# A change to a kernel

A Trainium2 kernel in raw Bass. Each change is traced through the code before it is run; then its result is given, and at the end why.

## The inputs

The reference program's inputs, by name, type and shape:

~~~text
L0_attn_x: float32 [2, 1024, 512]
L0_attn_W_in: float32 [512, 512]
L0_attn_W_out: float32 [512, 512]
L0_attn_log_A: float32 [32, 16]
L0_attn_W_dt: float32 [32, 512]
L0_attn_b_dt: float32 [32]
L0_ffn_w1: float32 [1365, 512]
L0_ffn_w3: float32 [1365, 512]
L0_ffn_w2: float32 [512, 1365]
L1_attn_q_kernel: float32 [16, 512, 128]
L1_attn_kv_kernel: float32 [2, 8, 512, 128]
L1_attn_out_kernel: float32 [16, 128, 512]
L1_attn_q_norm_scale: float32 [128]
L1_attn_k_norm_scale: float32 [128]
L1_ffn_router_weight: float32 [8, 512]
L1_ffn_gate_up_proj: float32 [8, 704, 512]
L1_ffn_down_proj: float32 [8, 512, 352]
L1_ffn_sh_gate_w: float32 [1408, 512]
L1_ffn_sh_up_w: float32 [1408, 512]
L1_ffn_sh_down_w: float32 [512, 1408]
L1_ffn_shared_gate_w: float32 [1, 512]
~~~

## The kernel

This version passes the check below. Parts that the changes do not touch are left out, as marked.

~~~python
from contextlib import ExitStack
import concourse.bass as bass
from concourse import mybir
F32 = mybir.dt.float32
F32R = mybir.dt.float32r
ALU = mybir.AluOpType
ACT = mybir.ActivationFunctionType
AX = mybir.AxisListType
P = 128
D = 512
KD = D // P
TOK = 2048
SEQ = 1024
BLK = 512
NB = TOK // BLK
TPB = BLK // P
NT = TOK // P
LN_EPS = 1e-5
class Sems:
    def __init__(self, nc, ctx, prefix):
        self.nc, self.prefix, self.made = nc, prefix, {}
        ctx.callback(self.clear)
# ... lines 23 to 26 left out
    def clear(self):
# ... lines 28 to 36 stand in the diff
        self.st, self.mv, self.ve, self.r, self.sh = sb("st", 6), sb("mv", 2), sb("ve", 1), sb("r", 1), sb("sh", 1)
        self.st2, self.mv2, self.ve2, self.r2 = sb("st2", 6), sb("mv2", 2), sb("ve2", 1), sb("r2", 1)
        self.nhalf = sb("nhalf", 1)
    def sem(self, n):
        return self.s(f"{self.name}_{n}")
    def yt(self, b, t):
        return self.y[:, TPB * b + t, :]
    def xb(self, b):
        return self.x[:, TPB * (b % self.slots):TPB * (b % self.slots) + TPB, :]
    def x_load(self, sp, b):
# ... lines 47 to 50 left out
        sp.dma_start(self.xb(b), self.x_src[BLK * b:BLK * (b + 1), :].rearrange("(t p) d -> p t d", p=P)) \
            .then_inc(self.sem(f"x_loaded{b % self.slots}"), 16)
    def x_store(self, sp, b):
# ... lines 54 to 137 stand in the diff
    return mm
HEADS = 32
FFN1_CHUNKS = 11
def recurrence_phase(nc, io, keep):
    xT_hi, xT_lo, y, ident = keep["xT_hi"], keep["xT_lo"], keep["y"], keep["ident"]
    with ExitStack() as ctx:
        s = Sems(nc, ctx, "rec")
        sb = lambda n, shape, dt=F32: ctx.enter_context(nc.sbuf_tensor("rec_" + n, shape, dt))
        ps = lambda n, shape: ctx.enter_context(nc.psum_tensor("rec_" + n, shape, F32))
# ... lines 147 to 158 left out
        x = sb("x", [P, TPB, D])
# ... lines 160 to 171 stand in the diff
            def x_in(b):
# ... lines 173 to 189 left out
            for b in range(NB):
                for _k in range(3 if b < NB - 1 else FFN1_CHUNKS - 9):
# ... lines 192 to 197 left out
                    sp.dma_start(absw[:, n % 2, 2, :], io["ffn_d"][n]).then_inc(s(f"absw{n % 2}"), 16)
                    n += 1
# ... lines 200 to 221 stand in the diff
                dve.wait_ge(s(f"x_in{b}"), 16)
                pre.x_stats(dve, b)
# ... lines 224 to 231 left out
            def scan(b, c):
                dve.wait_ge(s("xp"), KD * b + c + 1)
                dve.wait_ge(s("a"), KD * b + c + 1)
                if b % (SEQ // BLK) and c == 0:
                    dve.wait_ge(s("carry"), b)
                dve.tensor_tensor_scan(xp(b, c), a[:, c, :], xp(b, c),
                                       carry[:, c:c + 1] if b % (SEQ // BLK) else 0.0, ALU.mult, ALU.add) \
                    .then_inc(s("ys"), 1)
# ... lines 240 to 263 left out
                              wdt_hi[:, :, 0:HEADS].bitcast(F32), ALU.subtract).then_inc(s("wz_lo"), 1)
# ... lines 265 to 274 stand in the diff
                split_ys(b, (0, 1))
# ... lines 276 to 305 stand in the diff
            def abs_sums():
                n = chunk[0]
                if n == FFN1_CHUNKS:
                    return
                chunk[0] += 1
                act.wait_ge(s(f"absw{n % 2}"), 32 * (n // 2 + 1))
                for w in range(3):
                    act.activation(absw[:, n % 2, w, :], absw[:, n % 2, w, :], ACT.Abs,
                                   accum_out=keep["abs_sum"][:, w, n:n + 1]).then_inc(s("abs_sum"), 1)
# ... lines 315 to 348 left out
            def y_out(b, tiles):
                for t in tiles:
                    n = TPB * b + t
                    act.wait_ge(s("ps_out"), n + 1)
                    act.activation(y[:, n, :], ps_out[:, n % 2, :], ACT.Copy).then_inc(s("y_out"), 1)
# ... lines 354 to 379 left out
            for b in range(NB):
                for c in range(KD):
                    act.wait_ge(s("ys"), KD * b + c + 1)
                    if b >= 1 and c == 0:
                        act.wait_ge(s("ps_out"), TPB * b)
# ... lines 385 to 413 stand in the diff
                q = KD * b + c
                if c == 0:
                    pe.wait_ge(pre.sem("xT_lo"), TPB * (b + 1))
# ... lines 417 to 420 left out
                bb, cc = slice(BLK * b, BLK * (b + 1)), slice(P * c, P * (c + 1))
# ... lines 422 to 426 left out
                pe.wait_ge(pre.sem("xT_lo"), TPB * (b + 1))
# ... lines 428 to 443 left out
            def out_product(b, tiles):
                for t in tiles:
                    n = TPB * b + t
                    if t == 0:
                        pe.wait_ge(s("ys_lo"), KD * (b + 1))
                        pe.wait_ge(s("wout_lo"), 1)
                    if n >= 2:
                        pe.wait_ge(s("y_out"), n - 1)
                    tt = slice(P * t, P * (t + 1))
                    passes(pe, ps_out[:, n % 2, :], [(l[:, c, tt], r[:, c, :]) for c in range(KD) for l, r in
                                                     ((ys_hi, wout_hi), (ys_hi, wout_lo), (ys_lo, wout_hi))]) \
                        .then_inc(s("ps_out"), 1)
# ... lines 456 to 464 left out
            for c in range(KD):
                mm = pe.transpose(ps_dt[:, HEADS * c:HEADS * (c + 1)], lnexp[:, P * c:P * (c + 1)],
# ... lines 467 to 475 left out
            dt_product(1)
# ... lines 477 to 495 stand in the diff
GRAN = 32
CPG = 3
class Swiglu:
    def __init__(self, nc, ctx, s, name, io_gu, io_d, n_chunks, ternary, keep, x_src, x_dst, last_phase):
# ... lines 500 to 506 stand in the diff
        self.raw_gu, self.raw_d = sb("raw_gu", [P, CPG, 2 * D]), sb("raw_d", [P, CPG, D])
# ... lines 508 to 515 left out
        self.h_hi, self.h_lo = sb("h_hi", [P, CPG, BLK], F32R), sb("h_lo", [P, CPG, BLK], F32R)
# ... lines 517 to 526 stand in the diff
            with eng.Fori(1, self.groups - 1) as g:
                body(g, False, False)
        else:
            for g in range(1, self.groups - 1):
# ... lines 531 to 547 stand in the diff
            sp.wait_ge(self.s("h"), CPG * n - CPG)
        src = self.io_coef
# ... lines 550 to 554 left out
    def sp_program(self, sp):
# ... lines 556 to 565 stand in the diff
            for b in range(NB):
                if not self.ternary:
                    if b + 1 < NB:
                        self.load_coef(sp, g, b + 1)
# ... lines 570 to 602 stand in the diff
        dve.tensor_tensor(self.wd_lo[:, 0:size, :], self.raw_d[:, 0:size, :],
                          self.wd_hi[:, 0:size, :].bitcast(F32), ALU.subtract).then_inc(self.s("wd_split"), 1)
    def tern_op(self, dve, dst, src, w, tern_no, done):
        th, nth = self.scale[:, w:w + 1], self.scale[:, 3 + w:4 + w]
        tmp = self.tern[:, D * (tern_no % 2):D * (tern_no % 2) + D]
        dve.tensor_scalar(tmp, src, nth, -1.0, ALU.is_ge, ALU.add).then_inc(self.s("tern"), 1)
        dve.wait_ge(self.s("tern"), tern_no)
# ... lines 610 to 621 stand in the diff
    def gu_products(self, pe, g, b, c, first):
        s, q = self.s, self.qn(g, b, c)
# ... lines 624 to 630 stand in the diff
        for w, out, done in ((0, self.ps_g, "gate"), (1, self.ps_u, "up")):
# ... lines 632 to 637 left out
            passes(pe, out[:, slot, :], terms).then_inc(s(done), 1)
    def d_products(self, pe, g, b, size):
# ... lines 640 to 647 stand in the diff
                pe.wait_ge(s("acc"), m - 1)
            tt = slice(P * t, P * (t + 1))
            terms = []
            for c in range(size):
                terms += [(self.h_hi[:, c, tt], self.wd_hi[:, c, :]), (self.h_lo[:, c, tt], self.wd_hi[:, c, :])]
                if not self.ternary:
                    terms.append((self.h_hi[:, c, tt], self.wd_lo[:, c, :]))
            passes(pe, self.ps_d[:, t % 2, :], terms).then_inc(s("down"), 1)
# ... lines 656 to 662 stand in the diff
                    self.gu_products(pe, g, b, 1, first)
# ... lines 664 to 666 left out
                self.gu_products(pe, g, b, 0, first)
# ... lines 668 to 674 stand in the diff
                if last and not self.last_phase and b >= 2:
                    self.norm.turn(pe, b - 2, ident, (2, 3))
# ... lines 677 to 685 stand in the diff
        slot = q % 2 if isinstance(g, int) else (CPG * b + c) % 2
# ... lines 687 to 691 left out
    def split_hi(self, act, g, b, c, size):
        s, q, n = self.s, self.qn(g, b, c), NB * g + b
        slot = q % 2 if isinstance(g, int) else (CPG * b + c) % 2
        act.wait_ge(s("ps_read" if self.ternary else "h"), q + 1)
        if not (isinstance(n, int) and n < 1):
            act.wait_ge(s("down"), TPB * n)
        act.activation(self.h_hi[:, c, :], self.h[:, slot, :], ACT.Copy).then_inc(s("h_hi"), 1)
# ... lines 699 to 711 stand in the diff
                            nm.hi(act, b - 2, (0, 1))
# ... lines 713 to 721 left out
                    if b == NB - 1 and not last and not self.ternary:
# ... lines 723 to 734 stand in the diff
        dve.wait_ge(s("silu"), q + 1)
        dve.wait_ge(s("up"), q + 1)
# ... lines 737 to 744 left out
    def split_lo(self, dve, g, b, c):
        s, q = self.s, self.qn(g, b, c)
        slot = q % 2 if isinstance(g, int) else (CPG * b + c) % 2
# ... lines 748 to 756 stand in the diff
                dve.tensor_copy(yt, self.ps_d[:, t % 2, :]).then_inc(s("acc"), 1)
            else:
                dve.tensor_tensor(yt, self.ps_d[:, t % 2, :], yt, ALU.add).then_inc(s("acc"), 1)
# ... lines 760 to 772 stand in the diff
                            if last and norms and b >= 2:
# ... lines 774 to 779 left out
                        if last and norms and b >= 2:
                            nm.lo(dve, b - 2, (0, 1))
# ... lines 782 to 788 stand in the diff
                        if c == 1 and last and b >= 1:
# ... lines 790 to 792 left out
                        if c == size - 1 and last and norms and b >= 1:
# ... lines 794 to 829 stand in the diff
                        nm.y_rstd(pool, b - 1)
                    if not self.ternary:
# ... lines 832 to 836 left out
                        pool.tensor_tensor(self.h[:, slot, :], self.h[:, slot, :], self.coef[:, b % 2, c, :],
                                           ALU.mult).then_inc(s("h"), 1)
                if last and b >= 1:
                    nm.x_add(pool, b - 1)
# ... lines 841 to 850 stand in the diff
# ... lines 851 to 889 left out
def experts_phase(nc, io, keep):
    NL = 10
    with ExitStack() as ctx:
# ... lines 893 to 895 left out
        sb = lambda n, shape, dt=F32: ctx.enter_context(nc.sbuf_tensor("moe_" + n, shape, dt))
# ... lines 897 to 906 left out
        ident = keep["ident"]
# ... lines 908 to 1007 left out
KVH, GRP, HD = 8, 2, 128
BT = SEQ // P
WT = 3
# ... lines 1011 to 1014 left out
def attention_phase(nc, io, keep):
    with ExitStack() as ctx:
        s = Sems(nc, ctx, "att")
        sb = lambda n, shape, dt=F32: ctx.enter_context(nc.sbuf_tensor("att_" + n, shape, dt))
        ps = lambda n, shape: ctx.enter_context(nc.psum_tensor("att_" + n, shape, F32))
        xT_hi, xT_lo, y, ident = keep["xT_hi"], keep["xT_lo"], keep["y"], keep["ident"]
        raw_w, raw_o = sb("raw_w", [P, KD, D]), sb("raw_o", [P, GRP, D])
        w_hi, w_lo = sb("w_hi", [P, KD, D], F32R), sb("w_lo", [P, KD, D], F32R)
# ... lines 1023 to 1026 left out
        qkv = sb("qkv", [P, 2, D])
        sq = sb("sq", [P, 3 * HD])
        ss, ms, r = sb("ss", [P, 3]), sb("ms", [P, 3]), sb("r", [P, 4, 3])
        nhalf = sb("nhalf", [P, 3])
# ... lines 1031 to 1035 left out
        mx, nb_, sm, ri = sb("mx", [P, 2, GRP]), sb("nb", [P, 2, GRP]), sb("sm", [P, 2, GRP]), sb("ri", [P, 2, GRP])
# ... lines 1037 to 1046 stand in the diff
                for i in range(NT):
# ... lines 1048 to 1067 left out
        def _(sp):
# ... lines 1069 to 1088 left out
                load_o(k)
# ... lines 1090 to 1096 stand in the diff
            norm.const(pool)
            pool.memset(nhalf[:], -0.5).then_inc(s("nhalf"), 1)
            pool.memset(y[:], 0.0).then_inc(s("y_zero"), 1)
            pool.wait_ge(s("nhalf"), 1)
            def step(k, i, lagged):
# ... lines 1102 to 1119 left out
                for b, at in NORM_AT.items():
                    if isinstance(k, int) and (k, i) == at:
                        norm.y_rstd(pool, b)
# ... lines 1123 to 1131 stand in the diff
# ... lines 1132 to 1139 left out
            def step(k, i, lagged):
# ... lines 1141 to 1228 left out
                    dve.tensor_tensor(y[:, j, :], ps_o[:], y[:, j, :], ALU.add).then_inc(s("acc"), 1)
                for b, at in NORM_AT.items():
                    if isinstance(k, int) and (k, i) == at:
                        norm.y_stats(dve, b)
                        norm.y_shift(dve, b)
                        norm.x_stats(dve, b)
# ... lines 1235 to 1247 stand in the diff
                now = lagged(0)
# ... lines 1249 to 1272 left out
                if now:
                    _, n = now
# ... lines 1275 to 1281 stand in the diff
                pt = lagged(PT_LAG)
# ... lines 1283 to 1306 left out
                        norm.y_norm(act, b)
# ... lines 1308 to 1316 stand in the diff
                if i == 0:
# ... lines 1318 to 1324 stand in the diff
                if now and i:
                    project(k, i, now[1])
                tn = lagged(TURN_LAG)
                if tn:
# ... lines 1329 to 1331 left out
                    for h in range(3):
                        mm = pe.transpose(ps_t[:, P * h:P * (h + 1)], rot[:, j % 2, P * h:P * (h + 1)], ident[:])
# ... lines 1334 to 1384 left out
def build(nc, io):
    with ExitStack() as ctx:
        sb = lambda n, shape, dt=F32: ctx.enter_context(nc.sbuf_tensor(n, shape, dt))
        keep = {
            "ident": sb("ident", [P, P]),
            "xT_hi": sb("xT_hi", [P, KD, TOK], F32R),
            "xT_lo": sb("xT_lo", [P, KD, TOK], F32R),
            "y": sb("y", [P, NT, D]),
            "abs_sum": sb("abs_sum", [P, 3, FFN1_CHUNKS]),
# ... lines 1394 to 1414 left out
    up = np.concatenate([gu[:, I_MOE:].reshape(-1, D), f["L1_ffn_sh_up_w"]])
# ... lines 1416 to 1418 left out
    qkv = np.stack([np.concatenate([q[2 * k], q[2 * k + 1], kv[0, k], kv[1, k]], axis=1) for k in range(KVH)])
    qkv = qkv.reshape(KVH, KD, P, 4 * HD).transpose(0, 2, 1, 3)
# ... lines 1421 to 1444 left out
def kernel(**inputs):
# ... lines 1446 to 1451 left out
    io = {k: nc.dram_tensor("in_" + k, a.shape, F32, kind="ExternalInput").ap() for k, a in arrays.items()}
    io["x_mid"] = nc.dram_tensor("x_mid", (TOK, D), F32, kind="Internal").ap()
    io["coef"] = nc.dram_tensor("coef", (4 * MOE_CHUNKS, TOK), F32, kind="Internal").ap()
# ... lines 1455 to 1458 left out
~~~

## The check

Each version is built for the chip and then run in the instruction-level simulator with its race detector on. The run must end, and the outputs must be finite and agree with the reference within bounds. A version can fail by a data race, a semaphore race, a deadlock, NaN or inf, wrong values, a read of memory that it has not written, or a refusal by the build. The simulator fills memory that was never written with NaN and refuses most reads of bytes that still belong to an earlier tile.

## Change 1, to the kernel above

~~~diff
--- before.py
+++ after.py
@@ -28,9 +28,9 @@
         self.nc.clear_and_free_semaphores(list(self.made.values()))
         self.nc.all_engine_barrier()
 class BlockNorm:
-    def __init__(self, nc, ctx, name, sem, y, x, xT_hi, xT_lo, turned, x_src, x_dst, y_done):
+    def __init__(self, nc, ctx, name, sem, y, x, xT_hi, xT_lo, banks, x_src, x_dst, y_done):
         self.nc, self.s, self.name = nc, sem, name
-        self.y, self.x, self.xT_hi, self.xT_lo, self.turned = y, x, xT_hi, xT_lo, turned
+        self.y, self.x, self.xT_hi, self.xT_lo, self.banks = y, x, xT_hi, xT_lo, banks
         self.x_src, self.x_dst, self.y_done = x_src, x_dst, y_done
         self.slots = x.shape[1] // TPB if x is not None else 0
         sb = lambda n, w: ctx.enter_context(nc.sbuf_tensor(f"{name}_{n}", [P, TPB, w], F32))
@@ -54,84 +54,130 @@
         sp.wait_ge(self.sem("x_new"), TPB * (b + 1))
         sp.dma_start(self.x_dst[BLK * b:BLK * (b + 1), :].rearrange("(t p) d -> p t d", p=P), self.xb(b)) \
             .then_inc(self.sem(f"x_stored{b % self.slots}"), 16)
+    def x_store_tiles(self, sp, b):
+        for t in range(TPB):
+            n = TPB * b + t
+            sp.wait_ge(self.sem("x_new"), n + 1)
+            sp.dma_start(self.x_dst[P * n:P * (n + 1), :], self.xb(b)[:, t, :]).then_inc(self.sem("x_stored_tiles"), 16)
     def stores_done(self, sp):
         for k in range(self.slots):
-            sp.wait_ge(self.sem(f"x_stored{k}"), 16 * len(range(k, NB, self.slots)))
+            sp.wait_ge(self.sem(f"x_stored{k}"), 16 * len(range(k, NB - 1, self.slots)))
+        sp.wait_ge(self.sem("x_stored_tiles"), 16 * TPB)
     def const(self, pool):
         pool.memset(self.nhalf[:], -0.5).then_inc(self.sem("nhalf"), 1)
-    def _stats(self, dve, b, src, st, mv, ve, tag, ready=None):
-        for t in range(TPB):
-            if ready:
-                dve.wait_ge(self.sem(ready), TPB * b + t + 1)
+    def _stats(self, dve, b, src, st, mv, ve, tag, ready, tiles):
+        end = TPB * b + tiles[-1] + 1
+        for t in tiles:
+            ready(TPB * b + t)
             dve.bn_stats(st[:, t, :], src(t)).then_inc(self.sem(tag + "_part"), 1)
-        dve.wait_ge(self.sem(tag + "_part"), TPB * (b + 1))
-        for t in range(TPB):
+        dve.wait_ge(self.sem(tag + "_part"), end)
+        for t in tiles:
             dve.bn_aggr(mv[:, t, :], st[:, t, :]).then_inc(self.sem(tag + "_mv"), 1)
-        dve.wait_ge(self.sem(tag + "_mv"), TPB * (b + 1))
-        dve.tensor_scalar(ve[:], mv[:, :, 1:2], LN_EPS, None, ALU.add).then_inc(self.sem(tag + "_var"), 1)
-    def _rstd(self, pool, b, ve, r, tag):
+        dve.wait_ge(self.sem(tag + "_mv"), end)
+        ts = slice(tiles[0], tiles[-1] + 1)
+        dve.tensor_scalar(ve[:, ts, :], mv[:, ts, 1:2], LN_EPS, None, ALU.add) \
+            .then_inc(self.sem(tag + "_var"), len(tiles))
+    def _rstd(self, pool, b, ve, r, tag, tiles):
         if b == 0:
             pool.wait_ge(self.sem("nhalf"), 1)
-        pool.wait_ge(self.sem(tag + "_var"), b + 1)
-        pool.tensor_tensor(r[:], ve[:], self.nhalf[:], ALU.pow).then_inc(self.sem(tag + "_rstd"), 1)
-    def y_stats(self, dve, b):
-        self.y_done(dve, b)
-        self._stats(dve, b, lambda t: self.yt(b, t), self.st, self.mv, self.ve, "y")
-    def y_rstd(self, pool, b):
-        self._rstd(pool, b, self.ve, self.r, "y")
-    def y_shift(self, dve, b):
-        dve.wait_ge(self.sem("y_rstd"), b + 1)
-        dve.scalar_tensor_tensor(out=self.sh[:], in0=self.mv[:, :, 0:1], scalar=-1.0, in1=self.r[:],
-                                 op0=ALU.mult, op1=ALU.mult).then_inc(self.sem("y_shift"), 1)
-    def y_norm(self, act, b):
-        act.wait_ge(self.sem("y_shift"), b + 1)
-        for t in range(TPB):
+        pool.wait_ge(self.sem(tag + "_var"), TPB * b + tiles[-1] + 1)
+        ts = slice(tiles[0], tiles[-1] + 1)
+        pool.tensor_tensor(r[:, ts, :], ve[:, ts, :], self.nhalf[:, ts, :], ALU.pow) \
+            .then_inc(self.sem(tag + "_rstd"), len(tiles))
+    def y_stats(self, dve, b, tiles=range(TPB)):
+        self._stats(dve, b, lambda t: self.yt(b, t), self.st, self.mv, self.ve, "y",
+                    lambda n: self.y_done(dve, n), tiles)
+    def y_rstd(self, pool, b, tiles=range(TPB)):
+        self._rstd(pool, b, self.ve, self.r, "y", tiles)
+    def y_shift(self, dve, b, tiles=range(TPB)):
+        dve.wait_ge(self.sem("y_rstd"), TPB * b + tiles[-1] + 1)
+        ts = slice(tiles[0], tiles[-1] + 1)
+        dve.scalar_tensor_tensor(out=self.sh[:, ts, :], in0=self.mv[:, ts, 0:1], scalar=-1.0, in1=self.r[:, ts, :],
+                                 op0=ALU.mult, op1=ALU.mult).then_inc(self.sem("y_shift"), len(tiles))
+    def y_norm(self, act, b, tiles=range(TPB)):
+        act.wait_ge(self.sem("y_shift"), TPB * b + tiles[-1] + 1)
+        for t in tiles:
             act.activation(self.yt(b, t), self.yt(b, t), ACT.Identity, bias=self.sh[:, t, :],
                            scale=self.r[:, t, :]).then_inc(self.sem("y_normed"), 1)
-    def x_add(self, pool, b):
+    def x_add(self, pool, b, tiles=range(TPB)):
         pool.wait_ge(self.sem(f"x_loaded{b % self.slots}"), 16 * (b // self.slots + 1))
-        for t in range(TPB):
+        for t in tiles:
             pool.wait_ge(self.sem("y_normed"), TPB * b + t + 1)
             pool.tensor_tensor(self.xb(b)[:, t, :], self.xb(b)[:, t, :], self.yt(b, t), ALU.add) \
                 .then_inc(self.sem("x_new"), 1)
-    def x_stats(self, dve, b):
-        self._stats(dve, b, lambda t: self.xsrc(b, t), self.st2, self.mv2, self.ve2, "x",
-                    None if self.x is None else "x_new")
+    def x_stats(self, dve, b, tiles=range(TPB)):
+        def ready(n):
+            if self.x is not None:
+                dve.wait_ge(self.sem("x_new"), n + 1)
+        self._stats(dve, b, lambda t: self.xsrc(b, t), self.st2, self.mv2, self.ve2, "x", ready, tiles)
     def xsrc(self, b, t):
         return self.xb(b)[:, t, :] if self.x is not None else self.yt(b, t)
-    def x_rstd(self, pool, b):
-        self._rstd(pool, b, self.ve2, self.r2, "x")
-    def x_norm(self, dve, b):
-        dve.wait_ge(self.sem("x_rstd"), b + 1)
-        for t in range(TPB):
+    def x_rstd(self, pool, b, tiles=range(TPB)):
+        self._rstd(pool, b, self.ve2, self.r2, "x", tiles)
+    def x_norm(self, dve, b, tiles=range(TPB)):
+        dve.wait_ge(self.sem("x_rstd"), TPB * b + tiles[-1] + 1)
+        for t in tiles:
             dve.tensor_scalar(self.yt(b, t), self.xsrc(b, t), self.mv2[:, t, 0:1], self.r2[:, t, :],
                               ALU.subtract, ALU.mult).then_inc(self.sem("x_normed"), 1)
+    def bank(self, b, t):
+        banks = self.banks(b)
+        return banks[t % len(banks)]
     def turn(self, pe, b, ident, tiles=range(TPB)):
-        nbank = self.turned.shape[1]
         for t in tiles:
             n = TPB * b + t
             pe.wait_ge(self.sem("x_normed"), n + 1)
-            if n >= nbank:
-                pe.wait_ge(self.sem("xT_lo"), n - nbank + 1)
+            reuse = n - t if t < len(self.banks(b)) else n - len(self.banks(b)) + 1
+            if reuse:
+                pe.wait_ge(self.sem("xT_lo"), reuse)
             for c in range(KD):
-                mm = pe.transpose(self.turned[:, n % nbank, P * c:P * (c + 1)], self.yt(b, t)[:, P * c:P * (c + 1)],
-                                  ident[:])
+                mm = pe.transpose(self.bank(b, t)[:, P * c:P * (c + 1)], self.yt(b, t)[:, P * c:P * (c + 1)], ident[:])
             mm.then_inc(self.sem("turned"), 1)
-    def _turned(self, n):
-        return self.turned[:, n % self.turned.shape[1], :].rearrange("p (c t) -> p c t", c=KD)
+    def _turned(self, b, t):
+        return self.bank(b, t).rearrange("p (c t) -> p c t", c=KD)
     def hi(self, act, b, tiles=range(TPB)):
         for t in tiles:
             n = TPB * b + t
             act.wait_ge(self.sem("turned"), n + 1)
-            act.activation(self.xT_hi[:, :, P * n:P * (n + 1)], self._turned(n), ACT.Copy) \
+            act.activation(self.xT_hi[:, :, P * n:P * (n + 1)], self._turned(b, t), ACT.Copy) \
                 .then_inc(self.sem("xT_hi"), 1)
     def lo(self, dve, b, tiles=range(TPB)):
         for t in tiles:
             n = TPB * b + t
             dve.wait_ge(self.sem("xT_hi"), n + 1)
-            dve.tensor_tensor(self.xT_lo[:, :, P * n:P * (n + 1)], self._turned(n),
+            dve.tensor_tensor(self.xT_lo[:, :, P * n:P * (n + 1)], self._turned(b, t),
                               self.xT_hi[:, :, P * n:P * (n + 1)].bitcast(F32), ALU.subtract) \
                 .then_inc(self.sem("xT_lo"), 1)
+    def dve_tiles(self, dve, b, before=None):
+        norms = self.xT_hi is not None
+        for t in range(TPB + 2):
+            if t < TPB:
+                if before:
+                    before(t)
+                self.y_stats(dve, b, (t,))
+                self.y_shift(dve, b, (t,))
+            if norms and 1 <= t <= TPB:
+                self.x_stats(dve, b, (t - 1,))
+                self.x_norm(dve, b, (t - 1,))
+            if norms and t >= 2:
+                self.lo(dve, b, (t - 2,))
+    def pool_tiles(self, pool, b):
+        norms = self.xT_hi is not None
+        for t in range(TPB + 1):
+            if t < TPB:
+                self.y_rstd(pool, b, (t,))
+            if norms and t >= 1:
+                self.x_rstd(pool, b, (t - 1,))
+            if t < TPB:
+                self.x_add(pool, b, (t,))
+    def act_tiles(self, act, b, before=None):
+        norms = self.xT_hi is not None
+        for t in range(TPB + 2):
+            if t < TPB:
+                if before:
+                    before(t)
+                self.y_norm(act, b, (t,))
+            if norms and t >= 2:
+                self.hi(act, b, (t - 2,))
 def passes(pe, out, terms):
     for i, (lhsT, rhs) in enumerate(terms):
         mm = pe.matmul(out, lhsT, rhs, start=(i == 0), stop=(i == len(terms) - 1))
@@ -160,12 +206,14 @@
         absw = sb("absw", [P, 2, 3, BLK])
         raw_dt = absw[:, 0, 0, :].rearrange("p (c h) -> p c h", c=KD)
         ps_xp, ps_dt, ps_dtb = ps("ps_xp", [P, 2, BLK]), ps("ps_dt", [P, BLK]), ps("ps_dtb", [P, BLK])
-        ps_out, ps_t1, ps_t2 = ps("ps_out", [P, 2, D]), ps("ps_t1", [P, 1, D]), ps("ps_t2", [P, 1, D])
+        ps_out, ps_t = ps("ps_out", [P, 2, D]), ps("ps_t", [P, 2, D])
         def xp(b, c):
             return raw[:, b % 2, BLK * c:BLK * (c + 1)]
-        pre = BlockNorm(nc, ctx, "pre", s, y, None, xT_hi, xT_lo, ps_t1, None, None, None)
-        post = BlockNorm(nc, ctx, "post", s, y, x, xT_hi, xT_lo, ps_t2, io["x"], io["x_mid"],
-                         lambda dve, b: dve.wait_ge(s("y_out"), TPB * (b + 1)))
+        pre = BlockNorm(nc, ctx, "pre", s, y, None, xT_hi, xT_lo,
+                        lambda b: [ps_t[:, 0, :]] if b else [ps_t[:, 0, :], ps_t[:, 1, :]], None, None, None)
+        post = BlockNorm(nc, ctx, "post", s, y, x, xT_hi, xT_lo,
+                         lambda b: [ps_t[:, 1, :]] if b < NB - 1 else [ps_t[:, 0, :], ps_t[:, 1, :]],
+                         io["x"], io["x_mid"], lambda dve, n: dve.wait_ge(s("y_out"), n + 1))
         block = ctx.enter_context(nc.Block())
         @block.sync
         def _(sp):
@@ -200,22 +248,23 @@
                 if b >= 1:
                     post.x_store(sp, b - 1)
                     post.x_load(sp, b)
-            post.x_store(sp, NB - 1)
+            post.x_store_tiles(sp, NB - 1)
             post.stores_done(sp)
         @block.gpsimd
         def _(pool):
             pre.const(pool)
             post.const(pool)
-            pre.x_rstd(pool, 0)
-            pre.x_rstd(pool, 1)
-            for b in range(NB + 1):
+            for b in range(3):
+                pre.x_rstd(pool, b)
+            for b in range(NB):
                 if b >= 1:
                     post.y_rstd(pool, b - 1)
-                if b + 2 < NB:
-                    pre.x_rstd(pool, b + 2)
+                if b + 3 < NB:
+                    pre.x_rstd(pool, b + 3)
                 if b >= 1:
                     post.x_add(pool, b - 1)
                     post.x_rstd(pool, b - 1)
+            post.pool_tiles(pool, NB - 1)
         @block.vector
         def _(dve):
             def pre_stats(b):
@@ -265,10 +314,12 @@
             weight_lo("wout", raw[:, 1, :], wout_hi[:].rearrange("p c e -> p (c e)"), wout_lo[:].rearrange("p c e -> p (c e)"))
             softplus(0)
             pre.lo(dve, 1)
+            pre_stats(2)
             for c in range(KD):
                 scan(0, c)
             keep_state(0)
             softplus(1)
+            pre.x_norm(dve, 2)
             for b in range(NB):
                 if b >= 1:
                     post.y_stats(dve, b - 1)
@@ -276,30 +327,33 @@
                 if b >= 1:
                     post.y_shift(dve, b - 1)
                 split_ys(b, (2, 3))
-                if b + 2 < NB:
-                    pre_stats(b + 2)
-                    pre.x_norm(dve, b + 2)
+                if b >= 2:
+                    post.lo(dve, b - 2, (3,))
+                if b + 3 < NB:
+                    pre_stats(b + 3)
+                    pre.x_norm(dve, b + 3)
                 if b + 1 < NB:
-                    scan(b + 1, 0)
-                    scan(b + 1, 1)
+                    for t in (0, 1):
+                        if b + 2 < NB:
+                            pre.lo(dve, b + 2, (t,))
+                        scan(b + 1, t)
                 if b >= 1:
                     post.x_stats(dve, b - 1)
                 if b + 1 < NB:
-                    scan(b + 1, 2)
-                    scan(b + 1, 3)
+                    for t in (2, 3):
+                        if b + 2 < NB:
+                            pre.lo(dve, b + 2, (t,))
+                        scan(b + 1, t)
                     keep_state(b + 1)
                 if b >= 1:
                     post.x_norm(dve, b - 1)
+                    post.lo(dve, b - 1, (0, 1))
                 if b + 2 < NB:
-                    pre.lo(dve, b + 2)
                     softplus(b + 2)
                 if b >= 1:
-                    post.lo(dve, b - 1)
-            post.y_stats(dve, NB - 1)
-            post.y_shift(dve, NB - 1)
-            post.x_stats(dve, NB - 1)
-            post.x_norm(dve, NB - 1)
-            post.lo(dve, NB - 1)
+                    post.lo(dve, b - 1, (2,))
+            post.lo(dve, NB - 2, (3,))
+            post.dve_tiles(dve, NB - 1)
         @block.scalar
         def _(act):
             chunk = [0]
@@ -385,29 +439,45 @@
                     act.activation(ys_hi[:, c, :], xp(b, c), ACT.Copy).then_inc(s("ys_hi"), 1)
                 if b + 1 < NB:
                     xp_out(b + 1, 0)
+                if b >= 2:
+                    post.hi(act, b - 2, (3,))
                 if b >= 1:
                     post.y_norm(act, b - 1)
                 if b + 1 < NB:
+                    if b + 2 < NB:
+                        pre.hi(act, b + 2, (0,))
                     xp_out(b + 1, 1)
                     for c in range(KD):
                         decays(b + 1, c)
                         if c + 2 < KD:
+                            if b + 2 < NB:
+                                pre.hi(act, b + 2, (c + 1,))
                             xp_out(b + 1, c + 2)
+                    if b + 2 < NB:
+                        pre.hi(act, b + 2, (3,))
                     abs_sums()
-                if b + 2 < NB:
-                    pre.hi(act, b + 2)
-                y_out(b, (0,))
                 abs_sums()
-                y_out(b, (1,))
+                if b == NB - 1:
+                    break
+                y_out(b, (0, 1))
+                if b >= 1:
+                    post.hi(act, b - 1, (0,))
                 abs_sums()
                 y_out(b, (2,))
+                if b >= 1:
+                    post.hi(act, b - 1, (1,))
                 if b + 2 < NB:
                     softplus(b + 2)
                 y_out(b, (3,))
                 if b >= 1:
-                    post.hi(act, b - 1)
-            post.y_norm(act, NB - 1)
-            post.hi(act, NB - 1)
+                    post.hi(act, b - 1, (2,))
+            y_out(NB - 1, (0, 1))
+            post.hi(act, NB - 2, (0,))
+            y_out(NB - 1, (2,))
+            post.hi(act, NB - 2, (1, 2))
+            y_out(NB - 1, (3,))
+            post.hi(act, NB - 2, (3,))
+            post.act_tiles(act, NB - 1)
         @block.tensor
         def _(pe):
             def xp_product(b, c):
@@ -477,19 +547,32 @@
             for b in range(NB):
                 if b + 1 < NB:
                     xp_product(b + 1, 0)
+                if b >= 2:
+                    post.turn(pe, b - 2, ident, (3,))
+                if b + 1 < NB:
+                    if b + 2 < NB:
+                        pre.turn(pe, b + 2, ident, (0,))
                     xp_product(b + 1, 1)
                     for c in range(KD):
                         dt_spread(b + 1, c)
                         if c + 2 < KD:
+                            if b + 2 < NB:
+                                pre.turn(pe, b + 2, ident, (c + 1,))
                             xp_product(b + 1, c + 2)
-                if b + 2 < NB:
-                    pre.turn(pe, b + 2, ident)
-                out_product(b, (0, 1, 2))
+                    if b + 2 < NB:
+                        pre.turn(pe, b + 2, ident, (3,))
+                out_product(b, (0, 1))
+                if b >= 1:
+                    post.turn(pe, b - 1, ident, (0,))
+                out_product(b, (2,))
+                if b >= 1:
+                    post.turn(pe, b - 1, ident, (1,))
                 if b + 2 < NB:
                     dt_product(b + 2)
                 out_product(b, (3,))
                 if b >= 1:
-                    post.turn(pe, b - 1, ident)
+                    post.turn(pe, b - 1, ident, (2,))
+            post.turn(pe, NB - 2, ident, (3,))
             post.turn(pe, NB - 1, ident)
 MOE_CHUNKS = 33
 EXPERTS, I_MOE, I_SHARED = 8, 352, 1408
@@ -500,7 +583,7 @@
         self.nc, self.s, self.ternary, self.keep = nc, s, ternary, keep
         self.io_gu, self.io_d = io_gu, io_d
         self.groups = -(-n_chunks // CPG)
-        self.last_size = n_chunks - CPG * (self.groups - 1)
+        self.first_size = n_chunks - CPG * (self.groups - 1)
         self.last_phase = last_phase
         sb = lambda n, shape, dt=F32: ctx.enter_context(nc.sbuf_tensor(f"{name}_{n}", shape, dt))
         ps = lambda n, shape: ctx.enter_context(nc.psum_tensor(f"{name}_{n}", shape, F32))
@@ -517,10 +600,15 @@
         x = sb("x", [P, (1 if ternary else 1) * TPB, D])
         self.ps_g, self.ps_u, self.ps_d = ps("ps_g", [P, 2, BLK]), ps("ps_u", [P, 2, BLK]), ps("ps_d", [P, 2, D])
         self.ps_t = ps("ps_t", [P, 2, D])
-        self.norm = BlockNorm(nc, ctx, name + "_n", s, keep["y"], x, None if last_phase else keep["xT_hi"], keep["xT_lo"], self.ps_t,
-                              x_src, x_dst, lambda dve, b: dve.wait_ge(s("acc"), TPB * (4 * (self.groups - 1) + b + 1)))
+        self.norm = BlockNorm(nc, ctx, name + "_n", s, keep["y"], x, None if last_phase else keep["xT_hi"], keep["xT_lo"],
+                              lambda b: [self.ps_t[:, 0, :], self.ps_t[:, 1, :]], x_src, x_dst,
+                              lambda dve, n: dve.wait_ge(s("acc"), NT * (self.groups - 1) + n + 1))
     def size(self, g):
-        return self.last_size if isinstance(g, int) and g == self.groups - 1 else CPG
+        return self.first_size if isinstance(g, int) and g == 0 else CPG
+    def start(self, g):
+        if isinstance(g, int) and g == 0:
+            return 0
+        return CPG * g if self.first_size == CPG else CPG * g - (CPG - self.first_size)
     def peel(self, eng, body):
         body(0, True, False)
         if self.groups > 4:
@@ -531,17 +619,18 @@
                 body(g, False, False)
         body(self.groups - 1, False, True)
     def qn(self, g, b, c):
-        return 12 * g + (self.size(g) * b if isinstance(g, int) else CPG * b) + c
+        return NB * self.start(g) + self.size(g) * b + c
+    def loads(self, g, c):
+        return 16 * (g + 1) if c < self.first_size else 16 * g
     def load_gu(self, sp, g, c):
-        if not (isinstance(g, int) and g == 0):
-            sp.wait_ge(self.s("w_split"), CPG * g - CPG + c + 1)
-        k = CPG * g + c
-        sp.dma_start(self.raw_gu[:, c, :], self.io_gu[k]).then_inc(self.s(f"raw_gu{c}"), 16)
+        if not (isinstance(g, int) and (g == 0 or g == 1 and c >= self.first_size)):
+            sp.wait_ge(self.s("w_split"), self.start(g - 1) + c + 1)
+        sp.dma_start(self.raw_gu[:, c, :], self.io_gu[self.start(g) + c]).then_inc(self.s(f"raw_gu{c}"), 16)
     def load_d(self, sp, g):
         if not (isinstance(g, int) and g == 0):
             sp.wait_ge(self.s("wd_split"), g)
         for c in range(self.size(g)):
-            sp.dma_start(self.raw_d[:, c, :], self.io_d[CPG * g + c]).then_inc(self.s("raw_d"), 16)
+            sp.dma_start(self.raw_d[:, c, :], self.io_d[self.start(g) + c]).then_inc(self.s("raw_d"), 16)
     def load_coef(self, sp, g, b):
         n = NB * g + b
         if not (isinstance(n, int) and n < 2):
@@ -556,10 +645,8 @@
         nm = self.norm
         def body(g, first, last):
             more = not last
-            nxt_last = isinstance(g, int) and g + 1 == self.groups - 1
-            n_next = self.last_size if nxt_last else CPG
             if more:
-                for c in range(n_next):
+                for c in range(CPG):
                     self.load_gu(sp, g + 1, c)
             if last:
                 nm.x_load(sp, 0)
@@ -570,33 +657,29 @@
                     elif more:
                         self.load_coef(sp, g + 1, 0)
                 if b == 0 and more:
-                    self.load_d_sized(sp, g + 1, n_next)
+                    self.load_d(sp, g + 1)
                 if last and b >= 1:
                     nm.x_store(sp, b - 1)
                     nm.x_load(sp, b)
             if last:
-                nm.x_store(sp, NB - 1)
+                nm.x_store_tiles(sp, NB - 1)
                 nm.stores_done(sp)
         if not self.ternary:
             self.load_coef(sp, 0, 0)
         self.peel(sp, body)
-    def load_d_sized(self, sp, g, size):
-        sp.wait_ge(self.s("wd_split"), g)
-        for c in range(size):
-            sp.dma_start(self.raw_d[:, c, :], self.io_d[CPG * g + c]).then_inc(self.s("raw_d"), 16)
     def first_loads(self, sp):
-        for c in range(CPG):
+        for c in range(self.first_size):
             self.load_gu(sp, 0, c)
         self.load_d(sp, 0)
     def w_hi(self, act, g, c):
-        act.wait_ge(self.s(f"raw_gu{c}"), 16 * (g + 1))
+        act.wait_ge(self.s(f"raw_gu{c}"), self.loads(g, c))
         act.activation(self.wgu_hi[:, c, :], self.raw_gu[:, c, :], ACT.Copy).then_inc(self.s("w_hi"), 1)
     def w_lo(self, dve, g, c):
-        dve.wait_ge(self.s("w_hi"), CPG * g + c + 1)
+        dve.wait_ge(self.s("w_hi"), self.start(g) + c + 1)
         dve.tensor_tensor(self.wgu_lo[:, c, :], self.raw_gu[:, c, :], self.wgu_hi[:, c, :].bitcast(F32),
                           ALU.subtract).then_inc(self.s("w_split"), 1)
     def wd_hi_(self, act, g, size):
-        act.wait_ge(self.s("raw_d"), 16 * CPG * (g + 1))
+        act.wait_ge(self.s("raw_d"), 16 * (self.start(g) + size))
         act.activation(self.wd_hi[:, 0:size, :], self.raw_d[:, 0:size, :], ACT.Copy).then_inc(self.s("wd_hi"), 1)
     def wd_lo_(self, dve, g, size):
         dve.wait_ge(self.s("wd_hi"), g + 1)
@@ -610,12 +693,12 @@
         op = dve.scalar_tensor_tensor(out=dst, in0=src, scalar=th, in1=tmp, op0=ALU.is_gt, op1=ALU.add)
         op.then_inc(self.s(done), 1)
     def tern_gu(self, dve, g, c, base):
-        dve.wait_ge(self.s(f"raw_gu{c}"), 16 * (g + 1))
+        dve.wait_ge(self.s(f"raw_gu{c}"), self.loads(g, c))
         for w in range(2):
             self.tern_op(dve, self.wgu_hi[:, c, D * w:D * (w + 1)], self.raw_gu[:, c, D * w:D * (w + 1)], w,
                          base + w + 1, "w_split" if w else "w_half")
     def tern_d(self, dve, g, size, base):
-        dve.wait_ge(self.s("raw_d"), 16 * (CPG * g + size))
+        dve.wait_ge(self.s("raw_d"), 16 * (self.start(g) + size))
         for c in range(size):
             self.tern_op(dve, self.wd_hi[:, c, :], self.raw_d[:, c, :], 2, base + c + 1,
                          "wd_split" if c == size - 1 else "w_half")
@@ -624,7 +707,7 @@
         slot = q % 2 if isinstance(g, int) else (CPG * b + c) % 2
         hi, lo = self.keep["xT_hi"], self.keep["xT_lo"]
         if b == 0:
-            pe.wait_ge(s("w_split"), CPG * g + c + 1)
+            pe.wait_ge(s("w_split"), self.start(g) + c + 1)
         if not (isinstance(q, int) and q < 2):
             pe.wait_ge(s("ps_read"), q - 1)
         bb = slice(BLK * b, BLK * (b + 1))
@@ -640,8 +723,7 @@
         s, n = self.s, NB * g + b
         if b == 0:
             pe.wait_ge(s("wd_split"), g + 1)
-        qq = self.qn(g, b, size) if isinstance(g, int) else CPG * n + CPG
-        pe.wait_ge(s("h_lo"), qq)
+        pe.wait_ge(s("h_lo"), self.qn(g, b, size))
         for t in range(TPB):
             m = TPB * n + t
             if not (isinstance(m, int) and m < 2):
@@ -656,7 +738,7 @@
     def pe_program(self, pe):
         ident = self.keep["ident"]
         def body(g, first, last):
-            size = self.size(g) if last else CPG
+            size = self.size(g)
             for b in range(NB):
                 if first and b == 0 and not self.ternary:
                     self.gu_products(pe, g, b, 0, first)
@@ -668,7 +750,7 @@
                 if b:
                     self.d_products(pe, g, b - 1, size)
                 elif not first:
-                    self.d_products(pe, g - 1, NB - 1, CPG)
+                    self.d_products(pe, g - 1, NB - 1, self.size(g - 1))
                 if last and not self.last_phase and b >= 2:
                     self.norm.turn(pe, b - 2, ident, (0, 1))
                 self.gu_products(pe, g, b, 1, first)
@@ -677,9 +759,11 @@
                 if size > 2:
                     self.gu_products(pe, g, b, 2, first)
         self.peel(pe, body)
-        self.d_products(pe, self.groups - 1, NB - 1, self.last_size)
         if not self.last_phase:
-            self.norm.turn(pe, NB - 2, ident)
+            self.norm.turn(pe, NB - 2, ident, (0, 1))
+        self.d_products(pe, self.groups - 1, NB - 1, CPG)
+        if not self.last_phase:
+            self.norm.turn(pe, NB - 2, ident, (2, 3))
             self.norm.turn(pe, NB - 1, ident)
     def silu(self, act, g, b, c):
         s, q = self.s, self.qn(g, b, c)
@@ -699,13 +783,13 @@
     def act_program(self, act):
         nm = self.norm
         def body(g, first, last):
-            size = self.size(g) if last else CPG
+            size = self.size(g)
             for b in range(NB):
                 for c in range(size):
                     if c == 0 and b:
                         self.split_hi(act, g, b - 1, size - 1, size)
                     elif c == 0 and not first:
-                        self.split_hi(act, g - 1, NB - 1, CPG - 1, CPG)
+                        self.split_hi(act, g - 1, NB - 1, self.size(g - 1) - 1, CPG)
                     self.silu(act, g, b, c)
                     if c == 0:
                         if last and not self.last_phase and b >= 2:
@@ -723,12 +807,13 @@
                         act.wait_ge(self.s("up"), self.qn(g, b, c) + 1)
                         self.w_hi(act, g + 1, c)
         self.peel(act, body)
-        self.split_hi(act, self.groups - 1, NB - 1, self.last_size - 1, self.last_size)
+        self.split_hi(act, self.groups - 1, NB - 1, CPG - 1, CPG)
+        def before(t):
+            if t == 2:
+                nm.hi(act, NB - 2, (2, 3))
         if not self.last_phase:
-            nm.hi(act, NB - 2)
-        nm.y_norm(act, NB - 1)
-        if not self.last_phase:
-            nm.hi(act, NB - 1)
+            nm.hi(act, NB - 2, (0, 1))
+        nm.act_tiles(act, NB - 1, None if self.last_phase else before)
     def times_up(self, dve, g, b, c):
         s, q = self.s, self.qn(g, b, c)
         slot = q % 2 if isinstance(g, int) else (CPG * b + c) % 2
@@ -748,9 +833,9 @@
         dve.wait_ge(s("h_hi"), q + 1)
         dve.tensor_tensor(self.h_lo[:, c, :], self.h[:, slot, :], self.h_hi[:, c, :].bitcast(F32), ALU.subtract) \
             .then_inc(s("h_lo"), 1)
-    def add_up(self, dve, g, b, first):
+    def add_up(self, dve, g, b, first, tiles=range(TPB)):
         s, n = self.s, NB * g + b
-        for t in range(TPB):
+        for t in tiles:
             dve.wait_ge(s("down"), TPB * n + t + 1)
             yt = self.keep["y"][:, TPB * b + t, :]
             if first:
@@ -760,13 +845,13 @@
     def dve_program(self, dve):
         nm, norms = self.norm, not self.last_phase
         def body(g, first, last):
-            size = self.size(g) if last else CPG
+            size = self.size(g)
             for b in range(NB):
                 for c in range(size):
                     if c == 0 and b:
                         self.split_lo(dve, g, b - 1, size - 1)
                     elif c == 0 and not first:
-                        self.split_lo(dve, g - 1, NB - 1, CPG - 1)
+                        self.split_lo(dve, g - 1, NB - 1, self.size(g - 1) - 1)
                     self.times_up(dve, g, b, c)
                     if c == 0:
                         if b:
@@ -782,7 +867,7 @@
                     else:
                         if c == 1 and b == 0 and not first:
                             if self.ternary:
-                                self.tern_d(dve, g, size, 9 * g + 2 * size)
+                                self.tern_d(dve, g, size, 3 * self.start(g) + 2 * size)
                             else:
                                 self.wd_lo_(dve, g, size)
                         self.split_lo(dve, g, b, c - 1)
@@ -794,36 +879,33 @@
                             nm.x_stats(dve, b - 1)
                     if b == NB - 1 and not last:
                         if self.ternary:
-                            nsz = self.last_size if isinstance(g, int) and g + 1 == self.groups - 1 else CPG
-                            if c < nsz:
-                                self.tern_gu(dve, g + 1, c, 9 * g + 9 + 2 * c)
+                            for cc in range(c, CPG if c == size - 1 else c + 1):
+                                dve.wait_ge(self.s("up"), self.qn(g, b, min(cc, size - 1)) + 1)
+                                self.tern_gu(dve, g + 1, cc, 3 * self.start(g + 1) + 2 * cc)
                         else:
                             self.w_lo(dve, g + 1, c)
         if self.ternary:
-            for c in range(CPG):
+            for c in range(self.first_size):
                 self.tern_gu(dve, 0, c, 2 * c)
-            self.tern_d(dve, 0, CPG, 2 * CPG)
+            self.tern_d(dve, 0, self.first_size, 2 * self.first_size)
         dve.wait_ge(self.s("y_zero"), 1)
         self.peel(dve, body)
         b, g = NB - 1, self.groups - 1
-        self.split_lo(dve, g, b, self.last_size - 1)
+        self.split_lo(dve, g, b, CPG - 1)
         if norms:
             nm.x_norm(dve, b - 1)
-        self.add_up(dve, g, b, False)
-        if norms:
-            nm.lo(dve, b - 1)
-        nm.y_stats(dve, b)
-        nm.y_shift(dve, b)
-        if norms:
-            nm.x_stats(dve, b)
-            nm.x_norm(dve, b)
-            nm.lo(dve, b)
+            nm.lo(dve, b - 1, (0, 1))
+        def before(t):
+            self.add_up(dve, g, b, False, (t,))
+            if norms and t == 2:
+                nm.lo(dve, b - 1, (2, 3))
+        nm.dve_tiles(dve, b, before)
     def pool_program(self, pool):
         nm, s = self.norm, self.s
         nm.const(pool)
         pool.memset(self.keep["y"][:, TPB * (NB - 1):TPB * NB, :], 0.0).then_inc(s("y_zero"), 1)
         def body(g, first, last):
-            size = self.size(g) if last else CPG
+            size = self.size(g)
             for b in range(NB):
                 for c in range(size):
                     if last and b >= 1 and c == 1:
@@ -841,10 +923,7 @@
                     if not self.last_phase:
                         nm.x_rstd(pool, b - 1)
         self.peel(pool, body)
-        nm.y_rstd(pool, NB - 1)
-        nm.x_add(pool, NB - 1)
-        if not self.last_phase:
-            nm.x_rstd(pool, NB - 1)
+        nm.pool_tiles(pool, NB - 1)
 FFN1_HIDDEN = 1365
 def ternary_phase(nc, io, keep):
     with ExitStack() as ctx:
@@ -1037,10 +1116,11 @@
         pT_hi, pT_lo = sb("pT_hi", [P, WT, GRP, P], F32R), sb("pT_lo", [P, WT, GRP, P], F32R)
         e_hi, e_lo = sb("e_hi", [P, 2, GRP, P], F32R), sb("e_lo", [P, 2, GRP, P], F32R)
         x = sb("x", [P, TPB, D])
-        ps_x, ps_t, ps_s = ps("ps_x", [P, 1, D]), ps("ps_t", [P, D]), ps("ps_s", [P, GRP, 512])
+        ps_xt, ps_s = ps("ps_xt", [P, 2, D]), ps("ps_s", [P, GRP, 512])
+        ps_x, ps_t = ps_xt[:, 0, :], ps_xt[:, 1, :]
         ps_pt, ps_e, ps_o = ps("ps_pt", [P, WT + 1, GRP, P]), ps("ps_e", [P, D]), ps("ps_o", [P, D])
-        norm = BlockNorm(nc, ctx, "n", s, y, x, xT_hi, xT_lo, ps_x, io["x_mid"], io["x_mid"],
-                         lambda dve, b: dve.wait_ge(s("acc"), NT * (KVH - 1) + TPB * (b + 1)))
+        norm = BlockNorm(nc, ctx, "n", s, y, x, xT_hi, xT_lo, lambda b: [ps_xt[:, 0, :], ps_xt[:, 1, :]],
+                         io["x_mid"], io["x_mid"], lambda dve, n: dve.wait_ge(s("acc"), NT * (KVH - 1) + n + 1))
         NORM_AT = {b: divmod(NT * (KVH - 1) + TPB * b + TPB - 1 + OUT_LAG + 1, NT) for b in range(NB - 1)}
         def heads(eng, step):
             def body(k, first):
@@ -1090,7 +1170,9 @@
             for b in range(NB):
                 if b:
                     norm.x_load(sp, b)
-                norm.x_store(sp, b)
+                if b < NB - 1:
+                    norm.x_store(sp, b)
+            norm.x_store_tiles(sp, NB - 1)
             norm.stores_done(sp)
         @block.gpsimd
         def _(pool):
@@ -1123,9 +1205,7 @@
                         norm.x_add(pool, b)
                         norm.x_rstd(pool, b)
             heads(pool, step)
-            norm.y_rstd(pool, NB - 1)
-            norm.x_add(pool, NB - 1)
-            norm.x_rstd(pool, NB - 1)
+            norm.pool_tiles(pool, NB - 1)
         @block.vector
         def _(dve):
             dve.wait_ge(s("tables"), 16 * 11)
@@ -1235,13 +1315,9 @@
                         norm.x_norm(dve, b)
             heads(dve, step)
             norm.lo(dve, 0)
-            norm.y_stats(dve, NB - 1)
-            norm.y_shift(dve, NB - 1)
             norm.lo(dve, 1)
-            norm.x_stats(dve, NB - 1)
             norm.lo(dve, 2)
-            norm.x_norm(dve, NB - 1)
-            norm.lo(dve, NB - 1)
+            norm.dve_tiles(dve, NB - 1)
         @block.scalar
         def _(act):
             def step(k, i, lagged):
@@ -1275,7 +1351,7 @@
                     act.wait_ge(s("proj"), n + 1)
                     wait(act, "rot", n - 1)
                     wait(act, "v_lo", n - 1)
-                    act.activation(qkv[:, i % 2, :], ps_x[:, 0, :], ACT.Copy).then_inc(s("qkv"), 1)
+                    act.activation(qkv[:, i % 2, :], ps_x, ACT.Copy).then_inc(s("qkv"), 1)
                     act.wait_ge(s("qkv"), n + 1)
                     wait(act, "ss", n)
                     act.activation(sq[:], qkv[:, i % 2, 0:3 * HD], ACT.Square).then_inc(s("sq"), 1)
@@ -1308,9 +1384,8 @@
             heads(act, step)
             norm.hi(act, 0)
             norm.hi(act, 1)
-            norm.y_norm(act, NB - 1)
             norm.hi(act, 2)
-            norm.hi(act, NB - 1)
+            norm.act_tiles(act, NB - 1)
         @block.tensor
         def _(pe):
             def project(k, i, n):
@@ -1318,7 +1393,7 @@
                     pe.wait_ge(s("w_lo"), KD * k + KD)
                 wait(pe, "qkv", n)
                 tt = slice(P * i, P * (i + 1))
-                passes(pe, ps_x[:, 0, :], [(l[:, c, tt], r_[:, c, :]) for c in range(KD) for l, r_ in
+                passes(pe, ps_x, [(l[:, c, tt], r_[:, c, :]) for c in range(KD) for l, r_ in
                                            ((xT_hi, w_hi), (xT_hi, w_lo), (xT_lo, w_hi))]).then_inc(s("proj"), 1)
             def step(k, i, lagged):
                 now = lagged(0)
~~~

### Trace

1. Inventory, in diff order.
 - BlockNorm: `turned` becomes `banks(b)`. `_stats`, `_rstd` and the y/x helpers take `tiles`, and var/rstd/shift counts become per tile. `x_store_tiles`, `dve_tiles`, `pool_tiles` and `act_tiles` are new.
 - Recurrence: one `ps_t` of two banks is shared by `pre` and `post`. Turn/hi/lo are interleaved on PE, ACT and DVE. `pre_stats(2)` moves ahead of the loop. ACT gains a `break` at the last block.
 - Swiglu: the short group moves to the front (`first_size`, `start`, `loads`, `qn`), and the tail becomes tiled.
 - Attention: `ps_xt` joins `ps_x` and `ps_t`, and the tail becomes tiled.

2. PSUM space. Recurrence: `ps_xp` 2 + `ps_dt` 1 + `ps_dtb` 1 + `ps_out` 2 + `ps_t` 2 = 8 banks. Attention: `ps_xt` 2 + `ps_s` 2 + `ps_pt` (4·2·128 fp32) 2 + `ps_e` 1 + `ps_o` 1 = 8. Both fit exactly.

3. Is a bank reused too early? `reuse = n - t if t < len(...) else n - len + 1`. With two banks and b=3: t=0,1 wait 12, t=2 waits 13, t=3 waits 14. With one bank and b=1: t=0 waits 4, t=1 waits 5. Each value is at least the count after `lo` of the previous user. Across objects, post b=3 takes bank 0 from pre b=3. Its wait on post `xT_lo` 12 is met by a DVE op placed after every `pre.lo(3)`, and each `pre.lo` itself waited on ACT's `hi`. Post b=0 in bank 1 needs `x_normed`, which DVE issues after `pre.lo(0)`. The bank sharing is ordered.

4. Per-tile counts. A whole-block `_var` adds 4 and a single tile adds 1; the waits are `TPB*b + tiles[-1] + 1`. Block 2 brings the count to 12, and tile 0 of block 3 waits 13. `r`, `sh` and `ve` of block 2 are released before block 3, because Pool passed `x_add(2)` on `y_normed` 12 and DVE passed the wait of `y_shift(2)`. The increment of 4 by one compute instruction stands beside the Trainium skill's overview line that compute semaphores go by 1. No printed line shows a refusal, so this stays a small risk.

5. Stores. `stores_done` with one slot waits 16·3 = 48 for blocks 0 to 2 and 64 on `x_stored_tiles`. On `x_stored_tiles` only the full total is awaited, so early partial increments mislead nothing.

6. Recurrence interleave, b=0. PE: xp(1,0), turn(2,0), xp(1,1), spread 0, turn(2,1), xp(1,2), and so on. Turn(2,1) waits `lo(2,0)`, which DVE runs before `scan(1,0)`. ACT runs `hi(2,0)`, xp_out(1,1), decays(1,0), `hi(2,1)`. Scan(1,0) needs decays(1,0), whose spread precedes turn(2,1). No cycle.
 At b=1, post.turn(0,1) waits `lo(0,0)`, which needs `hi(0,0)` after y_out(1,1). Both products precede it.
 At b=2, turn(0,3) waits post `lo` 3, issued at the end of DVE's b=1. This also closes.

7. ACT's loop holds `abs_sums()` as well, and the new `break` cuts through it. Old calls for b<3: one inside `if b + 1 < NB`, one after `y_out(b, (0,))`, one after `y_out(b, (1,))`. That is 3 per block, 9 in all; b=3 gives the two outer ones, total 11 = `FFN1_CHUNKS`. SP loads `range(3 if b < NB - 1 else FFN1_CHUNKS - 9)`: 3+3+3+2 = 11.
 New b<3: inner, outer, then one after `y_out(b, (0, 1))`: still 3. New b=3: the inner is skipped, one outer call runs, then `if b == NB - 1: break`. The tail is y_out, post.hi and act_tiles, with no `abs_sums()`. Total 10.

8. Does anything printed make up the eleventh? The guard `if n == FFN1_CHUNKS: return` would permit a spare call, and lines 354 to 379 and the body of `softplus` are left out. Prologue use of `absw` is partly taken by `raw_dt`. SP's 3,3,3,2 pattern equals the old printed calls exactly, so on the printed lines the eleventh is missing. Then `accum_out=keep["abs_sum"][:, w, n:n + 1]` never runs for n=10, and `abs_sum[:, :, 10]` stays as the fill, NaN. The ternary thresholds `scale` are presumably reduced from it in left-out lines. The DMA of chunk 10 into `absw[:, 0]` also takes `absw0` to 96, which no printed wait meets before the semaphores are cleared.

9. Ternary groups: 11 chunks give 4 groups, `first_size` 2, starts 0,2,5,8. `qn` runs 0..7, 8..19, 20..31, 32..43. Slot 2 of `raw_gu` is first loaded for g=1, and `loads(1,2)` = 16. `raw_d` waits are 32, then 80. Tern numbers: 1–4, 5–6, base 6 for g=1, then `tern_d` base 12, next base 15. At g=0, c=1 the loop takes cc=1,2 with `up` ≥ 8. Consistent. For 33 chunks `first_size` is 3 and the symbolic forms reduce to the old ones.

10. Swiglu tail. PE: turn(2,(0,1)), d_products, turn(2,(2,3)), turn(3). d tile 3 waits for `acc` of tile 1, which DVE gives at t=1. At t=2 DVE does add_up(2), then `lo(2,(2,3))`, which needs ACT's `before(2)`. ACT reaches that after y_norm(1). Turn(3,2) waits 13, given by `lo(3,0)` at t=2. No cycle. With `xT_hi` None only the t<TPB parts run.

11. Attention tail. Bank 1 (`ps_t`) is first turned into after the head loop on PE, as far as the printed DVE and ACT tails suggest; PE's own call sites are left out. `ps_x` as a two-dimensional slice matches both changed uses.

12. Weighing. The banks, counts and interleaves close. The one place with no closing line is the lost `abs_sums()` at b=3, 10 calls against 11 chunks. On the printed lines it should leave NaN in `abs_sum` on every schedule, which would spread through the thresholds. An unawaited DMA increment before the clear is the second way it may show. The forecast is a failure by NaN, with doubt left by the unseen lines that could hold a spare call.

Verdict before the run: it produces NaN or inf (chance of passing: 42 in 100).

### Result

The version read memory that it had not written, or went out of bounds.

~~~text
RuntimeError: Attempt to read data for sbuf tensor abs_sum (id: 10) accessed memory that's partially uninitialized
~~~

## Trying a fix

Steps 7 and 8 found this fault. The message's `abs_sum` is partially uninitialized because only 10 of 11 columns are written. The tail behind `if b == NB - 1: break` must supply the eleventh `abs_sums()`, which keeps both the interleave and SP's 3, 3, 3, 2 loads.

~~~diff
--- before.py
+++ after.py
@@ -474,4 +474,5 @@
             y_out(NB - 1, (0, 1))
             post.hi(act, NB - 2, (0,))
+            abs_sums()
             y_out(NB - 1, (2,))
             post.hi(act, NB - 2, (1, 2))
~~~

The added call brings the printed total to 11, so column 10 is written and `absw0` at 96 is awaited. SP issues chunk 10 directly after chunk 9, before `x_store(2)`, and its buffer was freed by chunk 8, so no cycle appears. No count or space total changes elsewhere. The ternary, expert and attention parts may not have run yet; a second fault in their new counts or left-out lines is the main doubt. Chance of passing: 83 in 100.

The patched version passed the check.

The pass confirms that the eleventh `abs_sums()` cures the fault and that the rest of change 1 holds in the simulator; the patched version was not run on a chip. The only wait that the patch adds is the one inside the eleventh call, for chunk 10's load, and it gives up no part of the change. The forecast's "`absw0` at 96 is awaited" is false: `32 * (n // 2 + 1)` gives 192 for n = 10. Its "freed by chunk 8" rests on left-out SP lines.

## Why change 1 failed

The check refuses most reads of memory that the version has not written, and it refused this one. Each effective call of `abs_sums()` fills one column for three weights, so there must be at least `FFN1_CHUNKS` calls; the guard makes any further call return at once. Before the change, block 3's two calls stood in the loop body with no `break` between them. The reader is in left-out lines, likely those of the ternary thresholds. A chip would be harmed too: it would take leftover bytes in place of chunk 10's sums.

The trace in hindsight. The fault was found, but not the form of failure: the verdict expected NaN, while the checker refused the read of unwritten bytes first. Step 7 decided it with its count of calls.

Step 8 is false in "takes `absw0` to 96". Chunk 10 is the sixth on that slot, so the count to wait for is 192. This unawaited load is absent from the patched version, whose eleventh call waits for it.

The failing run settles that no left-out line supplies a spare call in time for the read. Step 8 rested on a guess about the reader of `abs_sum`, and step 11 on left-out PE call sites.

To carry over. When a `break` or a peeled last iteration is put into a loop that also carries a side task, recount that task's calls over all blocks and the tail against the number of chunks it must cover.
